# Masked cross-attention with residual, followed by a mixture-of-experts feed-forward layer

A Trainium2 kernel in raw Bass, and a series of changes to it. Each change is traced through the code, then its result is given.

The kernel runs five engine programs that are ordered only by counted semaphores. Over 32 batches, PE projects context thirds two batches ahead, computes score "units" for the next batch's row maxima, and computes scores and values for the current batch; ScalarE takes exponentials and high parts, GpSimd subtracts to get low parts, VectorE takes maxima and normalises, and sync moves rows and key parts. `ORDER`, built by `batch_order`, fixes one sequence of work items, and PE, ScalarE and VectorE each execute their own subsequence of it, while `kvin`, `cxp`, `kst`, `qs` and `qb` are double buffers. Afterwards the output projection, a second layer norm, top-6 expert choice and a loop over hidden tiles produce the result, with operands split into high and low parts.

## The inputs

The reference program's inputs, by name, type and shape:

~~~text
x: float32 [32, 56, 256]
ctx_2048: float32 [32, 1500, 256]
mask_BxS2_bf1: bool [32, 1500]
L0_xattn_Wq: float32 [256, 256]
L0_xattn_Wk: float32 [256, 64]
L0_xattn_Wv: float32 [256, 64]
L0_xattn_Wo: float32 [256, 256]
L0_ffn_gate_w: float32 [256, 32]
L0_ffn_wg: float32 [32, 256, 96]
L0_ffn_wu: float32 [32, 256, 96]
L0_ffn_wd: float32 [32, 96, 256]
L0_ffn_sg: float32 [256, 192]
L0_ffn_su: float32 [256, 192]
L0_ffn_sd: float32 [192, 256]
~~~

## The kernel

This version passes the check below. Parts that the changes do not touch are left out, as marked.

~~~python
from contextlib import ExitStack
import numpy as np
import concourse.bass as bass
from concourse import mybir
F32 = mybir.dt.float32
BF16 = mybir.dt.bfloat16
U8 = mybir.dt.uint8
F32R = mybir.dt.float32r
ALU = mybir.AluOpType
ACT = mybir.ActivationFunctionType
AX_X = mybir.AxisListType.X
B, NQ, D = 32, 56, 256
NK = 1500
G, J, DH = 4, 4, 16
H = G * J
T = B * NQ
NT = T // 128
BLK = 448
NBLK = T // BLK
TM = BLK // 4
NM = T // TM
E, TOPK, FE, FS = 32, 6, 96, 192
HID = E * FE + FS
NH = -(-HID // 128)
HP = NH * 128
EPS = 1e-5
THIRD = [(0, 512), (512, 512), (1024, NK - 1024)]
CHUNK = [(c, min(128, NK - c)) for c in range(0, NK, 128)]
NC = len(CHUNK)
QH = H * NQ
TQ = 2 * NQ
NU = 3 * 2 * G
def batch_order():
    cost = {"st": 36, "pv": 41, "kv": 64, "vt": 22, "last": 41, "mx": 15, "qb": 0, "o": 0, "cx": 0}
    work = []
    for c in range(NC):
        if c == NC - 1:
            work.append(("mx",))
        work.append(("st", c))
        if c == 0:
            work += [("last",), ("o", 0), ("vt", 2)]
        if c in (2, 3, 4):
            work.append(("o", c - 1))
        if c == 5:
            work.append(("qb",))
        if c in KV_STEPS:
            work.append(("kv", KV_STEPS.index(c), 0))
        if c:
            work.append(("pv", c - 1))
        if c in KV_STEPS:
            work.append(("kv", KV_STEPS.index(c), 1))
        if c + 1 in KV_STEPS:
            work.append(("cx", KV_STEPS.index(c + 1)))
        if c in (4, 8):
            work.append(("vt", c // 4 - 1))
    last = sum(cost[w[0]] for w in work) - UNITS_END
    order, done, n = [], 0, 0
    for w in work:
        order.append(w)
        done += cost[w[0]]
        burst = 0
        while n < NU and burst < UNITS_BURST and done >= UNITS_BEGIN + (last - UNITS_BEGIN) * n / (NU - 1):
            order.append(("u", n))
            n += 1
            burst += 1
    assert n == NU
    return order
UNITS_BEGIN, UNITS_END, UNITS_BURST = 80, 330, 2
KV_STEPS = (2, 6, 10)
ORDER = batch_order()
QBANDS = [0, 0, 0, 1, 1, 2]
NBAND = len(QBANDS)
BANDS = NBAND * DH
EXTRA = BANDS
MASKROW = EXTRA + 12
ROWS = MASKROW + 1
MASKED = -2.0 ** 100
PARTS = [(0, 0), (0, 1), (1, 0)]
VSTEPS = [1, 2, 4]
UP = list(range(16, 32)) * 2
CREDIT = 2
def _dram_in(nc, name, shape, dt):
    return nc.dram_tensor(name, shape, dt, kind="ExternalInput").ap()
def build(nc, x_nat, x_tr, ctx_tr, mask, w_q, w_kv, w_o, gate_w, w_moe, c_ident, c_identb, c_krows,
          c_qrows, c_sel, out_tr):
    ctx = ExitStack()
    with ctx:
        def sb(name, shape, dt, scope=ctx):
            return scope.enter_context(nc.sbuf_tensor(name, shape, dt))
        def sem(name):
            return ctx.enter_context(nc.semaphore(name))
# ... lines 92 to 118 left out
        kst = [kst0, sb("kst1", [ROWS, G, NK], BF16, att)]
        kvf = [sb(f"kvf{p}", [128, 512], F32, att) for p in range(2)]
        kparts = [sb(f"kparts{p}", [64, 3, 512], BF16, att) for p in range(2)]
        kres = sb("kres", [64, 512], F32, att)
        vaug = [sb(f"vaug{p}", [128, NC, G, 32], F32, att) for p in range(2)]
        probs = [sb(f"probs{p}", [128, QH], F32, att) for p in range(2)]
        qs = [sb(f"qs{p}", [ROWS, QH], BF16, att) for p in range(2)]
        qb = [sb(f"qb{p}", [ROWS, QH], BF16, att) for p in range(2)]
        zero = sb("zero", [ROWS, 1], BF16, att)
        maxp = sb("maxp", [TQ, 2 * G, 3], F32, att)
        nmax = sb("nmax", [TQ, 2 * G], F32, att)
        nres = sb("nres", [TQ, 2 * G], F32, att)
        nparts = sb("nparts", [TQ, 2 * G, 3], BF16, att)
        maskin = probs[0][:, :].bitcast(U8)[0:B, 0:NK]
        maskb = probs[1][:, :].bitcast(BF16)[0:B, 0:NK]
        qf = [sb(f"qf{p}", [128, BLK], F32, att) for p in range(2)]
        qres = sb("qres", [128, BLK], F32, att)
        ssum, srec = (qf[p][:, 0:224] for p in range(2))
# ... lines 137 to 165 left out
        stp = [ctx.enter_context(nc.psum_tensor(f"stp{p}", [128, 2, 512], F32)) for p in range(2)]
        sbk = [ctx.enter_context(nc.psum_tensor(f"sbk{p}", [128, 512], F32)) for p in range(2)]
        obk = ctx.enter_context(nc.psum_tensor("obk", [128, 512], F32))
        misc = ctx.enter_context(nc.psum_tensor("misc", [128, 512], F32))
        sbkb = sbk[0][:, :].bitcast(BF16)
        qbank = [stp[0][:, 0, :], stp[0][:, 1, :], stp[1][:, 0, :], stp[1][:, 1, :]]
        k_parts = nc.dram_tensor("k_parts", (2, 3, DH * G, NK), BF16, kind="Internal").ap()
        q_parts = nc.dram_tensor("q_parts", (2, 128, 3, T), BF16, kind="Internal").ap()
        mask_bias = nc.dram_tensor("mask_bias", (B, NK), BF16, kind="Internal").ap()
        x_in = sem("x_in")
        wkv_in = sem("wkv_in")
        wq_in = sem("wq_in")
        small_in = sem("small_in")
        resid_in = sem("resid_in")
        mask_in = sem("mask_in")
        rows_in = sem("rows_in")
        mask_cut = sem("mask_cut")
        mask_out = sem("mask_out")
        ones_set = sem("ones_set")
        vec = sem("vec")
        var_done = sem("var_done")
        std_done = sem("std_done")
        xn_done = sem("xn_done")
        xt_ready = sem("xt_ready")
        xt_done = sem("xt_done")
# ... lines 191 to 224 left out
        x2T_done = sem("x2T_done")
        x2_cut = sem("x2_cut")
        lg_ready = sem("lg_ready")
        score_done = sem("score_done")
        chosen_done = sem("chosen_done")
        cp_step = sem("cp_step")
        ct_ready = sem("ct_ready")
        ct_done = sem("ct_done")
        sel_in = sem("sel_in")
        NWP = 4
        WP = [(n * NH // NWP, (n + 1) * NH // NWP) for n in range(NWP)]
        w_in = [sem(f"w_in{n}") for n in range(NWP)]
        gu_ready = sem("gu_ready")
# ... lines 238 to 245 left out
        def first_batch(part):
            part(-2, -1, 0, kv=True)
        def over_batches(eng, part):
            part(-1, -1, 1, kv=True, turn=True)
            part(-1, -1, 1, nxt=True)
            part(0, 0, 0, now=True, nxt=True, turn=True, kv=True)
            part(1, 0, 1, now=True, nxt=True, turn=True, kv=True, end=True)
            with eng.Fori(1, B // 2 - 1) as i:
                for p in range(2):
                    part(2 * i + p, i, p, now=True, nxt=True, turn=True, kv=True, end=True)
            part(B - 2, B // 2 - 1, 0, now=True, nxt=True, turn=True, end=True)
            part(B - 1, B // 2 - 1, 1, now=True, end=True)
            part(B, B // 2, 0, end=True)
        def included(now, nxt, turn, kv, end):
            has = {"st": now, "pv": now, "u": nxt, "qb": nxt, "mx": nxt, "kv": kv, "cx": kv, "last": end, "o": end}
            return [w for w in ORDER if (turn if w == ("vt", 2) else kv if w[0] == "vt" else has[w[0]])]
        def turned_shares(t):
            bank = [stp[1][:, 1, :], stp[0][:, 0, :], sbk[0][:, :], sbk[1][:, :]][t]
            return bank.bitcast(BF16)[0:3 * E, 0:BLK]
        def wait_weights(eng, k):
            for n, (a, _) in enumerate(WP):
                if k == a:
                    eng.wait_ge(w_in[n], 16)
        def after(b, i, p, t):
            n = (t + 1) % 3
            k0, ks = THIRD[n]
            if n:
                return 3 * (b + 2) + n, kvin[p][:, :, k0:k0 + ks], cxp[(p + n) % 2], ks, None
            q = (p + 1) % 2
            return 3 * (b + 3), kvin[q][:, :, k0:k0 + ks], cxp[q], ks, (kvin_in[q], 16 * (i + 2 + p))
        @block.sync
        def _(sync):
            def load_kvin(p):
                sync.dma_start(kvin[p][:, :, :], ctx_tr[p].rearrange("(h p) k -> p h k", p=128)) \
                    .then_inc(kvin_in[p], 16)
# ... lines 281 to 285 left out
            sync.dma_start(wq[:, :, :], w_q.rearrange("(h p) n -> p h n", p=128)).then_inc(wq_in, 16)
            sync.dma_start(kst[0][EXTRA:MASKROW, :, :], c_krows).then_inc(rows_in, 16)
            load_kvin(1)
            sync.dma_start(qst[EXTRA:ROWS, :, :], c_qrows).then_inc(rows_in, 16)
            for dst, src in [(identb[:, :], c_identb), (wo[:, :, :], w_o),
                             (gate[:, :, :], gate_w.rearrange("(h p) n -> p h n", p=128))]:
                sync.dma_start(dst, src).then_inc(small_in, 16)
            sync.wait_ge(mask_cut, 1)
            sync.dma_start(mask_bias, maskb).then_inc(mask_out, 16)
            sync.wait_ge(mask_out, 16)
            def part(b, i, p, now=False, nxt=False, turn=False, kv=False, end=False):
                if now and kv:
                    load_ctx(b + 3, (p + 3) % 2)
                for t in range(3 if kv else 0):
                    k0, ks = THIRD[t]
                    k = 3 * (b + 2) + t
                    if t == 2 and turn and not now:
                        load_ctx(b + 3, (p + 3) % 2)
                    sync.wait_ge(k_cut, 3 * k + 3)
                    for a, z in [(0, 1), (1, 3)]:
                        if now and a == 1:
                            sync.wait_ge(st_ready, NC * b + 4 * t + 4)
                        sync.dma_start(k_parts[p, a:z, :, k0:k0 + ks].rearrange("n r k -> r n k"),
                                       kparts[(p + t) % 2][:, a:z, 0:ks]).then_inc(kw_done, 16)
                    sync.wait_ge(kw_done, 32 * (k + 1))
                    for band, m in [(0, 3), (3, 2), (5, 1)]:
                        sync.dma_start(kst[p][band * DH:(band + m) * DH, :, k0:k0 + ks],
                                       k_parts[p, 0:m, :, k0:k0 + ks].rearrange("n (d g) k -> (n d) g k", g=G)) \
                            .then_inc(kst_in[p][t], 16)
                    sync.dma_start(kst[p][MASKROW:ROWS, :, k0:k0 + ks],
                                   row(mask_bias, b + 2)[:, k0:k0 + ks].unsqueeze(1).to_broadcast([1, G, ks])) \
                        .then_inc(kst_in[p][t], 16)
            def row(a, r):
                return a[bass.ds(r, 1), :]
            def load_ctx(r, n):
                sync.wait_ge(cx_cut[1], 3 * (r - 1))
                src = ctx_tr[bass.ds(r, 1)].rearrange("o (h p) k -> p (o h) k", p=128)
                sync.dma_start(kvin[n][:, :, :], src).then_inc(kvin_in[n], 16)
            first_batch(part)
            for m in range(2):
                sync.wait_ge(q_cut, 3 * NBLK * (m + 1))
                sync.dma_start(q_parts[m], qparts[m]).then_inc(qw_done, 16)
            sync.wait_ge(qw_done, 32)
            sync.dma_start(kst[1][EXTRA:MASKROW, :, :], c_krows).then_inc(rows_in, 16)
            for m in range(2):
                for band, n in enumerate(QBANDS):
                    sync.dma_start(qst[band * DH:band * DH + DH, m * 8:m * 8 + 8, :],
                                   q_parts[m, :, n].rearrange("(d h) t -> d h t", h=8)).then_inc(qst_in, 16)
            over_batches(sync, part)
            sync.wait_ge(qs_done, B)
            sync.wait_ge(cx_cut[1], 3 * B + 1)
            sync.wait_ge(kvin_in[0], 16 * (B // 2 + 1))
            sync.wait_ge(kvin_in[1], 16 * (B // 2))
# ... lines 339 to 341 left out
            sync.wait_ge(st_ready, NC * (B - 1))
            sync.wait_ge(cx_cut[1], 3 * B + 1)
            sync.dma_start(resid[:, :, :], x_tr.rearrange("(h p) t -> p h t", p=128)).then_inc(resid_in, 16)
            sync.wait_ge(norm_step, 4 * B)
            sync.dma_start(sel[:, :], c_sel).then_inc(sel_in, 16)
            with sync.Fori(0, NBLK) as t:
                sync.wait_ge(out_done, t + 1)
                sync.dma_start(out_tr.rearrange("(h p) t -> p h t", p=128)[:, :, bass.ds(t * BLK, BLK)],
                               resid[:, :, bass.ds(t * BLK, BLK)]).then_inc(out_sent, 16)
            sync.wait_ge(out_sent, 16 * NBLK)
        @block.tensor
        def _(pe):
            def turn(src, n, banks, ready, before, base):
                pe.wait_ge(before, base + 2 * n + 2)
                if n >= 2:
# ... lines 357 to 362 left out
            def scores(b, p, c):
                k0, ks = CHUNK[c]
                if c == 0:
                    pe.wait_ge(qmax_done, b + 1)
                pe.wait_ge(exp_done, NC * b + c - 1 + CREDIT)
                for g in range(G):
                    mm = pe.matmul(stp[c % 2][0:ks, g // 2, (g % 2) * 224:(g % 2) * 224 + 224],
                                   kst[p][:, g, k0:k0 + ks], qb[p][:, g * 224:g * 224 + 224], start=True, stop=True)
                mm.then_inc(st_ready, 1)
# ... lines 372 to 383 left out
            def unit(b, i, n, u):
# ... lines 385 to 392 left out
                pe.matmul(sbk[u % 2][0:TQ, 0:ks], qs[n][:, q * TQ:q * TQ + TQ],
                          kst[n][:, q // 2, k0:k0 + ks], start=True, stop=True).then_inc(s_ready, 1)
            def project(b, p, t, h):
                k0, ks = THIRD[t]
                if h == 0:
                    if not isinstance(b, int) or b or t:
                        pe.wait_ge(v_done, 4 * b + (VSTEPS[t - 1] if t else 0))
                    pe.wait_ge(cx_cut[1], 3 * b + t + 1)
                for n, (a, z) in enumerate(PARTS):
                    mm = pe.matmul(misc[:, 0:ks], wkvp[a][:, h, :], cxp[(p + t) % 2][z][:, h, 0:ks],
                                   start=(h == 0 and n == 0), stop=(h == 1 and n == 2))
                if h == 1:
                    mm.then_inc(kv_ready, 1)
            def turn_v(b, p, t):
                pe.wait_ge(kv_out, 2 * (3 * b + t) + 2)
                for a in range(4):
                    ks = CHUNK[4 * t + a][1]
                    mm = pe.transpose(misc[0:ks, a * 128:a * 128 + 128],
                                      kvf[(p + t) % 2][:, a * 128:a * 128 + ks], ident[:, :])
                mm.then_inc(vt_ready, 1)
            def turn_max(b):
                pe.wait_ge(nmax_step, 5 * (b + 1))
                for q in range(2 * G):
                    mm = pe.transpose(sbkb[EXTRA:EXTRA + 3, q * TQ:q * TQ + TQ], nparts[:, q, :],
                                      identb[0:TQ, 0:TQ])
                mm.then_inc(nmaxT_ready, 1)
            def part(b, i, p, now=False, nxt=False, turn=False, kv=False, end=False):
                for w in included(now, nxt, turn, kv, end):
                    if w[0] == "st":
                        scores(b, p, w[1])
                    elif w[0] == "pv":
                        values(b, p, w[1])
                    elif w[0] == "u":
                        unit(b + 1, i + p, (p + 1) % 2, w[1])
                    elif w[0] == "kv":
                        project(b + 2, p, w[1], w[2])
                    elif w[0] == "vt" and w[1] == 2:
                        turn_v(b + 1, (p + 1) % 2, 2)
                    elif w[0] == "vt":
                        turn_v(b + 2, p, w[1])
                    elif w[0] == "mx":
                        turn_max(b + 1)
                    elif w[0] == "last":
                        values(b - 1, (p + 1) % 2, NC - 1)
# ... lines 437 to 439 left out
            for n in range(NT // 2):
                turn(xnat, n, sbk, xt_ready, xn_done, 0)
            pe.wait_ge(xt_done, NT // 2)
            pe.wait_ge(wq_in, 16)
            for m in range(2):
                for t in range(NBLK):
                    if m:
                        pe.wait_ge(q_out, 2 * (NBLK * (m - 1) + t + 1))
                    for h in range(2):
                        mm = pe.matmul(qbank[t][:, 0:BLK], wq[:, h, m * 128:m * 128 + 128],
                                       xnT[:, h, bass.ds(t * BLK, BLK)], start=(h == 0), stop=(h == 1))
                    mm.then_inc(q_ready, 1)
            pe.wait_ge(q_out, 4 * NBLK)
            pe.wait_ge(small_in, 48)
            pe.wait_ge(rows_in, 48)
            over_batches(pe, part)
            def project_out(t):
                for h in range(2):
                    if t:
                        pe.wait_ge(res_done, 2 * t - 1 + h)
                    for j in range(J):
                        mm = pe.matmul(stp[0][:, h, 0:BLK], wo[:, j, h * 128:h * 128 + 128],
                                       attn[:, j, t * BLK:t * BLK + BLK], start=(j == 0), stop=(j == J - 1))
                    mm.then_inc(y_ready, 1)
# ... lines 464 to 482 left out
            def route(t):
                pe.wait_ge(x2T_done, 2 * (t + 1))
                for a in range(4):
                    for h in range(2):
                        n = 4 * t + a
                        mm = pe.matmul(stp[1][0:TM, 0, n * E:n * E + E], x2T[t % 2][:, h, a * TM:a * TM + TM],
                                       gate[:, h, :], start=(h == 0), stop=(h == 1))
                mm.then_inc(lg_ready, 1)
            def turn_shares(t):
                pe.wait_ge(cp_step, 5 * (t + 1))
                for a in range(4):
                    mm = pe.transpose(turned_shares(t)[:, a * TM:a * TM + TM], cparts[:, 4 * t + a, :],
                                      identb[0:TM, 0:TM])
                mm.then_inc(ct_ready, 1)
            pe.wait_ge(norm_step, 4 * B)
            project_out(0)
# ... lines 499 to 512 left out
            route(3)
            pe.wait_ge(res_done, 2 * NBLK)
            pe.wait_ge(x1_done, 2 * NBLK)
            for t in range(NBLK):
                turn_shares(t)
            pe.wait_ge(score_done, 2)
            pe.wait_ge(ct_done, NBLK)
            pe.wait_ge(sel_in, 16)
            pe.wait_ge(x2_cut, NBLK)
            def down(s, k):
                pe.wait_ge(hid_step, 4 * s + 4)
# ... lines 524 to 529 left out
            def tiles(t, first):
                for k in range(NH):
                    s = NH * t + k
                    if not (first and k < 2):
                        pe.wait_ge(hid_step, 4 * (s - 2) + 2)
                    pe.wait_ge(gu_cut[1], s + 1)
                    for o in range(2):
                        for h in range(2):
                            for n, (a, z) in enumerate(PARTS):
                                pe.matmul(stp[k % 2][:, o, 0:BLK], wgup[k % 2][a][:, 2 * o + h, :],
                                          x2p[z][:, h, bass.ds(t * BLK, BLK)],
                                          start=(h == 0 and n == 0), stop=(h == 1 and n == 2))
                    pe.matmul(sbk[k % 2][:, 0:BLK], sel[:, k * 128:k * 128 + 128], combine[:, bass.ds(t * BLK, BLK)],
                              start=True, stop=True).then_inc(gu_ready, 1)
                    if k == 2 and not first:
                        pe.wait_ge(out_done, t)
                    if not (first and k < 2):
                        down(s - 2, (k - 2) % NH)
# ... lines 548 to 550 left out
            for k in (NH - 2, NH - 1):
                down(NH * (NBLK - 1) + k, k)
        @block.scalar
        def _(act):
            act.wait_ge(ones_set, 1)
            for n in range(CREDIT):
                nc.scalar.activation(warm[:, n:n + 1], warm[:, n:n + 1], ACT.Exp).then_inc(exp_done, 1)
            act.wait_ge(var_done, 1)
            nc.scalar.activation(std[:, 0:NT], var[:, 0:NT], ACT.Sqrt).then_inc(std_done, 1)
            def take_v(b, p, t):
                act.wait_ge(vt_ready, 3 * b + t + 1)
                for a, z, ks in ([(0, 4, 128)] if t < 2 else [(0, 3, 128), (3, 4, CHUNK[-1][1])]):
                    nc.scalar.copy(vaug[p][0:ks, 4 * t + a:4 * t + z, :, 0:DH],
                                          misc[0:ks, :].rearrange("k (c w g d) -> k c w g d", w=2, g=G, d=DH)
                                          [:, a:z, 1]).then_inc(v_done, 1)
            def part(b, i, p, now=False, nxt=False, turn=False, kv=False, end=False):
                for w in included(now, nxt, turn, kv, end):
                    if w[0] == "st":
                        c = w[1]
                        ks = CHUNK[c][1]
                        act.wait_ge(st_ready, NC * b + c + 1)
                        nc.scalar.activation(probs[c % 2][0:ks, :].rearrange("k (a n) -> k a n", a=2),
                                             stp[c % 2][0:ks, :, 0:448], ACT.Exp).then_inc(exp_done, 1)
                    elif w[0] == "vt" and w[1] == 2:
                        take_v(b + 1, (p + 1) % 2, 2)
                    elif w[0] == "vt":
                        take_v(b + 2, p, w[1])
                    elif w[0] == "kv" and w[2] == 1:
                        t = w[1]
                        k = 3 * (b + 2) + t
                        n = (p + t) % 2
                        ts = THIRD[t][1]
                        act.wait_ge(kv_ready, k + 1)
                        if not isinstance(k, int) or k >= 2:
                            act.wait_ge(vt_ready, k - 1)
                            act.wait_ge(k_cut, 3 * (k - 1))
                            act.wait_ge(kw_done, 32 * (k - 1))
                        nc.scalar.copy(kparts[n][:, 0, 0:ts], misc[0:64, 0:ts]).then_inc(kv_out, 1)
                        nc.scalar.copy(kvf[n][:, 0:ts], misc[:, 0:ts]).then_inc(kv_out, 1)
                    elif w[0] == "cx":
                        k, src, dst, ks, load = after(b, i, p, w[1])
                        if load:
                            act.wait_ge(*load)
                        if not isinstance(k, int) or k >= 2:
                            act.wait_ge(kv_ready, k - 1)
                        nc.scalar.copy(dst[0][:, :, 0:ks], src).then_inc(cx_cut[0], 1)
            act.wait_ge(wkv_in, 32)
            nc.scalar.copy(wkvp[0][:, :, :], wkv[:, :, :]).then_inc(wkv_cut[0], 1)
            act.wait_ge(kvin_in[0], 16)
            nc.scalar.copy(cxp[0][0][:, :, :], kvin[0][:, :, 0:512]).then_inc(cx_cut[0], 1)
            act.wait_ge(ones_set, 4)
            first_batch(part)
            for n in range(NT // 2):
                act.wait_ge(xt_ready, n + 1)
                nc.scalar.copy(xnT[:, :, n * 256:n * 256 + 256],
                               sbk[n % 2][:, :].rearrange("p (h t) -> p h t", h=2)).then_inc(xt_done, 1)
            for k in range(2 * NBLK):
                m, t = divmod(k, NBLK)
                act.wait_ge(q_ready, k + 1)
                nc.scalar.mul(qparts[m][:, 0, t * BLK:t * BLK + BLK], qbank[t][:, 0:BLK], DH ** -0.5) \
# ... lines 611 to 615 left out
            def take_x1(t):
                act.wait_ge(x1t_ready, t + 1)
                for a in range(2):
                    nc.scalar.copy(x1nat[:, 4 * t + 2 * a:4 * t + 2 * a + 2, :],
                                   sbk[a][0:TM, :].rearrange("p (a d) -> p a d", a=2)).then_inc(x1_done, 1)
            def root(t):
                c = slice(4 * t, 4 * t + 4)
                act.wait_ge(var_done, t + 2)
                nc.scalar.activation(std[0:TM, c], var[0:TM, c], ACT.Sqrt).then_inc(std_done, 1)
            def take_x2(t):
                act.wait_ge(x2t_ready, t + 1)
# ... lines 627 to 634 left out
            def take_scores(t, z):
                act.wait_ge(lg_ready, z)
                nc.scalar.activation(score[:, 4 * t:4 * z, 0:E],
                                     stp[1][0:TM, 0, 4 * t * E:4 * z * E].rearrange("p (n e) -> p n e", e=E),
                                     ACT.Sigmoid).then_inc(score_done, 1)
            def take_shares(t):
                act.wait_ge(ct_ready, t + 1)
                nc.scalar.copy(combine[0:3 * E, t * BLK:t * BLK + BLK], turned_shares(t)).then_inc(ct_done, 1)
            def cut_gu(k):
                nc.scalar.copy(wgup[k % 2][0][:, :, :], wmoe[:, k, 0:4, :]).then_inc(gu_cut[0], 1)
            def cut_d(k):
                nc.scalar.copy(wdp[k % 2][0][:, :, :], wmoe[:, k, 4:6, :]).then_inc(d_cut[0], 1)
# ... lines 647 to 665 left out
            def tiles(t, first):
                for k in range(NH):
                    act.wait_ge(gu_ready, NH * t + k + 1)
                    nc.scalar.activation(silu[k % 2][:, :], stp[k % 2][:, 0, 0:BLK], ACT.Silu).then_inc(silu_done, 1)
                    if first:
                        wait_weights(act, k + 2)
                    cut_gu((k + 2) % NH)
                    if not (first and k == 0):
                        cut_d((k - 1) % NH)
            tiles(0, True)
            with act.Fori(1, NBLK) as t:
                tiles(t, False)
            act.wait_ge(down_done, NH * NBLK - 2)
            cut_d(NH - 1)
        @block.gpsimd
        def _(pool):
            nc.gpsimd.memset(warm[:, :], 0.0).then_inc(ones_set, 1)
            nc.gpsimd.memset(zero[:, :], 0.0).then_inc(ones_set, 1)
            for n in range(2):
                nc.gpsimd.memset(vaug[n][:, :, :, DH:32], 1.0).then_inc(ones_set, 1)
            def take_q(b, p):
                nc.gpsimd.tensor_tensor(qs[p][:, :].rearrange("r (h q) -> r h q", h=H), qst[:, :, bass.ds(b * NQ, NQ)],
                                        zero[:, :].unsqueeze(2).to_broadcast([ROWS, H, NQ]), ALU.add) \
                    .then_inc(qs_done, 1)
            def part(b, i, p, now=False, nxt=False, turn=False, kv=False, end=False):
                for t in range(3 if kv else 0):
                    k, src, dst, ks, _ = after(b, i, p, t)
                    pool.wait_ge(cx_cut[0], k + 1)
                    nc.gpsimd.tensor_tensor(dst[1][:, :, 0:ks], src, dst[0][:, :, 0:ks], ALU.subtract) \
                        .then_inc(cx_cut[1], 1)
                    k = 3 * (b + 2) + t
                    n = (p + t) % 2
                    ts = THIRD[t][1]
                    pool.wait_ge(kv_out, 2 * k + 2)
                    if not (isinstance(k, int) and k == 0):
                        pool.wait_ge(k_cut, 3 * k)
                    nc.gpsimd.tensor_tensor(kres[:, 0:ts], kvf[n][0:64, 0:ts], kparts[n][:, 0, 0:ts],
                                            ALU.subtract).then_inc(k_cut, 1)
                    nc.gpsimd.tensor_tensor(kparts[n][:, 1, 0:ts], kvf[n][0:64, 0:ts], kparts[n][:, 0, 0:ts],
                                            ALU.subtract).then_inc(k_cut, 1)
                    pool.wait_ge(k_cut, 3 * k + 2)
                    nc.gpsimd.tensor_tensor(kparts[n][:, 2, 0:ts], kres[:, 0:ts], kparts[n][:, 1, 0:ts],
                                            ALU.subtract).then_inc(k_cut, 1)
                    if now and t == 1:
                        pool.wait_ge(st_ready, NC * b + 1)
                        pool.wait_ge(qb_done, b + 1)
                        take_q(b + 2, p)
                if nxt and not now:
                    pool.wait_ge(ones_set, 4)
                    pool.wait_ge(rows_in, 48)
                    pool.wait_ge(qst_in, 16 * 2 * NBAND)
                    take_q(0, 0)
                    take_q(1, 1)
            pool.wait_ge(wkv_cut[0], 1)
            nc.gpsimd.tensor_tensor(wkvp[1][:, :, :], wkv[:, :, :], wkvp[0][:, :, :], ALU.subtract) \
                .then_inc(wkv_cut[1], 1)
            pool.wait_ge(cx_cut[0], 1)
            nc.gpsimd.tensor_tensor(cxp[0][1][:, :, :], kvin[0][:, :, 0:512], cxp[0][0][:, :, :], ALU.subtract) \
                .then_inc(cx_cut[1], 1)
            first_batch(part)
            over_batches(pool, part)
            def cut_x2(t):
                c = slice(t * BLK, t * BLK + BLK)
                pool.wait_ge(x2_high, 2 * (t + 1))
                nc.gpsimd.tensor_tensor(x2p[1][:, :, c], x2T[t % 2][:, :, :], x2p[0][:, :, c], ALU.subtract) \
                    .then_inc(x2_cut, 1)
            def cut_shares(t):
                n = slice(4 * t, 4 * t + 4)
                w = wrec[:, n].unsqueeze(2).to_broadcast([TM, 4, E])
                pool.wait_ge(chosen_done, t + 1)
                nc.gpsimd.tensor_tensor(share[:, n], chosen[:, n], w, ALU.mult).then_inc(cp_step, 1)
                pool.wait_ge(cp_step, 5 * t + 1)
                nc.gpsimd.tensor_copy(cparts[:, n, 0:E], share[:, n]).then_inc(cp_step, 1)
                pool.wait_ge(cp_step, 5 * t + 2)
                nc.gpsimd.tensor_tensor(cres[:, n], share[:, n], cparts[:, n, 0:E], ALU.subtract).then_inc(cp_step, 1)
                pool.wait_ge(cp_step, 5 * t + 3)
                nc.gpsimd.tensor_copy(cparts[:, n, E:2 * E], cres[:, n]).then_inc(cp_step, 1)
                pool.wait_ge(cp_step, 5 * t + 4)
                nc.gpsimd.tensor_tensor(cparts[:, n, 2 * E:3 * E], cres[:, n], cparts[:, n, E:2 * E], ALU.subtract) \
                    .then_inc(cp_step, 1)
            def cut_gu(s, k):
                pool.wait_ge(gu_cut[0], s + 1)
                nc.gpsimd.tensor_tensor(wgup[k % 2][1][:, :, :], wmoe[:, k, 0:4, :], wgup[k % 2][0][:, :, :],
                                        ALU.subtract).then_inc(gu_cut[1], 1)
            def cut_d(s, k):
                pool.wait_ge(d_cut[0], s + 1)
                nc.gpsimd.tensor_tensor(wdp[k % 2][1][:, :, :], wmoe[:, k, 4:6, :], wdp[k % 2][0][:, :, :],
                                        ALU.subtract).then_inc(d_cut[1], 1)
            cut_x2(0)
            cut_x2(1)
            wait_weights(pool, 0)
            cut_gu(0, 0)
            cut_gu(1, 1)
            cut_x2(2)
            cut_shares(0)
            cut_x2(3)
            for t in range(1, NBLK):
                cut_shares(t)
            def tiles(t, first):
                for k in range(NH):
                    s = NH * t + k
                    if first:
                        wait_weights(pool, k + 2)
                    cut_gu(s + 2, (k + 2) % NH)
                    if not (first and k == 0):
                        cut_d(s - 1, (k - 1) % NH)
# ... lines 772 to 776 left out
        def _(dve):
            step = [0]
            def own(ins):
                ins.then_inc(vec, 1)
                step[0] += 1
                return step[0]
            dve.wait_ge(mask_in, 16)
            nc.vector.tensor_scalar(maskb, maskin, -1.0, -MASKED, ALU.add, ALU.mult) \
                .then_inc(mask_cut, 1)
            def layer_norm(x, rows, tiles, turn, done):
                c = slice(tiles[0], tiles[-1] + 1)
                r = slice(0, rows)
                for n in tiles:
                    last = own(nc.vector.bn_stats(stats[r, n, :], x[:, n, :]))
                dve.wait_ge(vec, last)
                for n in tiles:
                    last = own(nc.vector.bn_aggr(mv[r, n, :], stats[r, n, :]))
                dve.wait_ge(vec, last)
                nc.vector.tensor_scalar(var[r, c], mv[r, c, 1], EPS, None, ALU.add).then_inc(var_done, 1)
                dve.wait_ge(std_done, turn)
                dve.wait_ge(vec, own(nc.vector.reciprocal(rstd[r, c], std[r, c])))
                dve.wait_ge(vec, own(nc.vector.tensor_tensor(newt[r, c], rstd[r, c], rstd[r, c], ALU.mult)))
                dve.wait_ge(vec, own(nc.vector.tensor_tensor(newt[r, c], newt[r, c], var[r, c], ALU.mult)))
                dve.wait_ge(vec, own(nc.vector.tensor_scalar(newt[r, c], newt[r, c], -0.5, 1.5, ALU.mult, ALU.add)))
                dve.wait_ge(vec, own(nc.vector.tensor_tensor(rstd[r, c], rstd[r, c], newt[r, c], ALU.mult)))
                for n in tiles:
                    nc.vector.tensor_scalar(x[:, n, :], x[:, n, :], mv[r, n, 0:1], rstd[r, n:n + 1],
                                            ALU.subtract, ALU.mult).then_inc(done, 1)
            dve.wait_ge(x_in, 16)
            layer_norm(xnat, 128, range(NT), 1, xn_done)
            for k in range(2 * NBLK):
                m, t = divmod(k, NBLK)
                q = qparts[m][:, :, t * BLK:t * BLK + BLK]
                dve.wait_ge(q_out, 2 * (k + 1))
                nc.vector.tensor_tensor(qres[:, :], qf[k % 2][:, :], q[:, 0], ALU.subtract).then_inc(q_cut, 1)
                dve.wait_ge(q_cut, 3 * k + 1)
                nc.vector.tensor_copy(q[:, 1], qres[:, :]).then_inc(q_cut, 1)
                dve.wait_ge(q_cut, 3 * k + 2)
                nc.vector.tensor_tensor(q[:, 2], qres[:, :], q[:, 1], ALU.subtract).then_inc(q_cut, 1)
                dve.wait_ge(q_cut, 3 * k + 3)
            nc.vector.memset(nmax[:, :], 0.0).then_inc(o_done, 1)
# ... lines 818 to 836 left out
            def finish(b, n):
# ... lines 838 to 847 left out
                else:
                    o = attn[:, :, bass.ds(b * NQ, NQ)]
                    dve.wait_ge(norm_step, 4 * b + 3)
                    nc.vector.tensor_tensor(o, o, srec.rearrange("p (j q) -> p j q", j=J), ALU.mult) \
                        .then_inc(norm_step, 1)
            def part(b, i, p, now=False, nxt=False, turn=False, kv=False, end=False):
                bn = b + 1
                for w in included(now, nxt, turn, kv, end):
                    if w[0] == "u":
                        t, q = divmod(w[1], 2 * G)
                        dve.wait_ge(s_ready, NU * bn + w[1] + 1)
                        nc.vector.tensor_reduce(maxp[:, q, t:t + 1], sbk[w[1] % 2][0:TQ, 0:THIRD[t][1]], AX_X,
                                                ALU.max).then_inc(max_done, 1)
                    elif w[0] == "qb":
                        dve.wait_ge(qs_done, bn + 1)
                        if now:
                            dve.wait_ge(st_ready, NC * b + 1)
                        nc.vector.tensor_copy(qb[(p + 1) % 2][:, :], qs[(p + 1) % 2][:, :]).then_inc(qb_done, 1)
                    elif w[0] == "mx":
                        minus_max(bn, (p + 1) % 2)
                    elif w[0] == "o":
                        finish(b - 1, w[1])
# ... lines 870 to 873 left out
            def add_attention(t):
                for h in range(2):
                    dve.wait_ge(y_ready, 2 * t + h + 1)
                    r = resid[:, h, t * BLK:t * BLK + BLK]
                    nc.vector.tensor_tensor(r, r, stp[0][:, h, 0:BLK], ALU.add).then_inc(res_done, 1)
            def norm(t):
                dve.wait_ge(x1_done, 2 * (t + 1))
                layer_norm(x1nat, TM, range(4 * t, 4 * t + 4), t + 2, x2n_done)
            def choose(t):
                c = slice(4 * t, 4 * t + 4)
                dve.wait_ge(score_done, 1 if t < NBLK - 1 else 2)
                for n in range(4 * t, 4 * t + 4):
                    last = own(nc.vector.max(top8[:, n, :], score[:, n, :]))
                dve.wait_ge(vec, last)
                total = own(nc.vector.tensor_reduce(wsum[:, c], top8[:, c, 2:8], AX_X, ALU.add))
                for n in range(4 * t, 4 * t + 4):
                    last = own(nc.vector.match_replace(rest[:, n, :], top8[:, n, :], score[:, n, :], -1.0))
                dve.wait_ge(vec, total)
                total = own(nc.vector.tensor_scalar(wsum[:, c], wsum[:, c], 1e-20, None, ALU.add))
                dve.wait_ge(vec, total)
                total = own(nc.vector.reciprocal(wrec[:, c], wsum[:, c]))
                dve.wait_ge(vec, total)
                nc.vector.scalar_tensor_tensor(out=chosen[:, c, :], in0=rest[:, c, 0:E], scalar=0.0,
                                               in1=score[:, c, 0:E], op0=ALU.is_lt, op1=ALU.mult) \
                    .then_inc(chosen_done, 1)
            add_attention(0)
            add_attention(1)
            norm(0)
            add_attention(2)
            norm(1)
            add_attention(3)
            norm(2)
            norm(3)
            for t in range(NBLK):
                choose(t)
            def output(t):
                dve.wait_ge(down_done, NH * (t + 1))
                for h in range(2):
                    r = resid[:, h, bass.ds(t * BLK, BLK)]
                    ins = nc.vector.tensor_tensor(r, r, [obk, misc][h][:, 0:BLK], ALU.add)
                    if h == 0:
                        ins.then_inc(vec, 1)
                ins.then_inc(out_done, 1)
            def tiles(t, first):
                for k in range(NH):
                    s = NH * t + k
                    dve.wait_ge(silu_done, s + 1)
                    nc.vector.tensor_tensor(gated[:, :], silu[k % 2][:, :], stp[k % 2][:, 1, 0:BLK],
                                            ALU.mult).then_inc(hid_step, 1)
                    dve.wait_ge(hid_step, 4 * s + 1)
                    nc.vector.tensor_tensor(hid[:, :], gated[:, :], sbk[k % 2][:, 0:BLK], ALU.mult) \
                        .then_inc(hid_step, 1)
                    if not (first and k < 2):
                        dve.wait_ge(down_done, s - 1)
                    dve.wait_ge(hid_step, 4 * s + 2)
                    nc.vector.tensor_copy(hidp[k % 2][0][:, :], hid[:, :]).then_inc(hid_step, 1)
                    dve.wait_ge(hid_step, 4 * s + 3)
                    nc.vector.tensor_tensor(hidp[k % 2][1][:, :], hid[:, :], hidp[k % 2][0][:, :],
                                            ALU.subtract).then_inc(hid_step, 1)
                    if k == 1 and not first:
                        output(t - 1)
# ... lines 935 to 939 left out
def _bf16_parts(a):
    a = np.asarray(a, np.float64)
    parts = []
    for _ in range(3):
        h = a.astype(NP_BF16)
        parts.append(h)
        a = a - h.astype(np.float64)
    return parts
# ... lines 948 to 971 left out
def kernel(x, ctx_2048, mask_BxS2_bf1, L0_xattn_Wq, L0_xattn_Wk, L0_xattn_Wv, L0_xattn_Wo, L0_ffn_gate_w,
# ... lines 973 to 975 left out
    def f(a):
        return np.asarray(a)
    def wide(routed, shared):
        a = np.concatenate([f(routed).transpose(1, 0, 2).reshape(D, E * FE), f(shared)], 1)
        return np.pad(a, ((0, 0), (0, HP - HID)))
# ... lines 981 to 1002 left out
    out = nc.dram_tensor("out_tr", (D, T), F32, kind="ExternalOutput").ap()
# ... lines 1004 to 1007 left out
~~~

## The check

Each version is built for the chip and then run in the instruction-level simulator with its race detector on. The run must end, and the outputs must be finite and agree with the reference within bounds. A version can fail by a data race (a PSUM bank conflict among them), a semaphore race, a deadlock, NaN or inf, wrong values, a read of memory that it has not written, or a refusal by the build. The simulator fills memory that was never written with NaN and refuses most reads of bytes that still belong to an earlier tile.

## Change 1, to the kernel above

~~~diff
--- before.py
+++ after.py
@@ -49,8 +49,8 @@
             work.append(("pv", c - 1))
         if c in KV_STEPS:
             work.append(("kv", KV_STEPS.index(c), 1))
-        if c + 1 in KV_STEPS:
-            work.append(("cx", KV_STEPS.index(c + 1)))
+        if c - 1 in KV_STEPS:
+            work.append(("cx", KV_STEPS.index(c - 1)))
         if c in (4, 8):
             work.append(("vt", c // 4 - 1))
     last = sum(cost[w[0]] for w in work) - UNITS_END
@@ -299,8 +299,6 @@
                 for t in range(3 if kv else 0):
                     k0, ks = THIRD[t]
                     k = 3 * (b + 2) + t
-                    if t == 2 and turn and not now:
-                        load_ctx(b + 3, (p + 3) % 2)
                     sync.wait_ge(k_cut, 3 * k + 3)
                     for a, z in [(0, 1), (1, 3)]:
                         if now and a == 1:
@@ -315,6 +313,8 @@
                     sync.dma_start(kst[p][MASKROW:ROWS, :, k0:k0 + ks],
                                    row(mask_bias, b + 2)[:, k0:k0 + ks].unsqueeze(1).to_broadcast([1, G, ks])) \
                         .then_inc(kst_in[p][t], 16)
+                if kv and turn and not now:
+                    load_ctx(b + 3, (p + 3) % 2)
             def row(a, r):
                 return a[bass.ds(r, 1), :]
             def load_ctx(r, n):
@@ -689,10 +689,6 @@
                     .then_inc(qs_done, 1)
             def part(b, i, p, now=False, nxt=False, turn=False, kv=False, end=False):
                 for t in range(3 if kv else 0):
-                    k, src, dst, ks, _ = after(b, i, p, t)
-                    pool.wait_ge(cx_cut[0], k + 1)
-                    nc.gpsimd.tensor_tensor(dst[1][:, :, 0:ks], src, dst[0][:, :, 0:ks], ALU.subtract) \
-                        .then_inc(cx_cut[1], 1)
                     k = 3 * (b + 2) + t
                     n = (p + t) % 2
                     ts = THIRD[t][1]
@@ -706,6 +702,10 @@
                     pool.wait_ge(k_cut, 3 * k + 2)
                     nc.gpsimd.tensor_tensor(kparts[n][:, 2, 0:ts], kres[:, 0:ts], kparts[n][:, 1, 0:ts],
                                             ALU.subtract).then_inc(k_cut, 1)
+                    k, src, dst, ks, _ = after(b, i, p, t)
+                    pool.wait_ge(cx_cut[0], k + 1)
+                    nc.gpsimd.tensor_tensor(dst[1][:, :, 0:ks], src, dst[0][:, :, 0:ks], ALU.subtract) \
+                        .then_inc(cx_cut[1], 1)
                     if now and t == 1:
                         pool.wait_ge(st_ready, NC * b + 1)
                         pool.wait_ge(qb_done, b + 1)
~~~

The change puts each "cx" copy on ScalarE one step after its "kv" step instead of one before, moves GpSimd's matching subtract behind the `k_cut` steps, and moves the `load_ctx` of the `turn and not now` part behind its loop over `t`. Two things are to be checked: whether `project` always finds its `cx_cut[1]` count reachable without a cycle, and whether that `load_ctx` can issue without depending on the copy awaiting `kvin_in[0]`.

`project` of third `k` waits for `cx_cut[1]` at `k + 1`. With `KV_STEPS = (2, 6, 10)` the "kv" items stand at steps 2, 6 and 10, and the "cx" items now stand at 3, 7 and 11. For third `k`, GpSimd waits for `kv_out` at `2 * k + 2`, makes three `k_cut` steps, and then subtracts third `k + 1`. ScalarE keeps the same order: two `kv_out` copies of `k`, then the copy of `k + 1`, which needs `kv_ready` at `k`. Every one of these waits names work earlier in `ORDER`, and the copy made at step 3 precedes the `project` at step 6. No circle forms.

The moved call is `load_ctx(2, 0)`, in `part(-1, -1, 1, kv=True, turn=True)`. Sync reaches it after `k_cut` 12, 15 and 18. Count 18 belongs to third 5 and needs `kv_out` 12, which ScalarE raises at step 10. The copy that awaits `kvin_in[0]` at 32 is at step 11, and GpSimd's wait for it stands behind the `k_cut` steps. The load's own wait, `cx_cut[1]` at 3, is met in `first_batch`. The load therefore issues first and releases the copy.

Verdict: it passes the check.

Result: the version passed the check.

## Change 2, to the kernel above

This one passes the check and is taken as given; a later change starts from it.

~~~diff
--- before.py
+++ after.py
@@ -39,9 +39,9 @@
         work.append(("st", c))
         if c == 0:
             work += [("last",), ("o", 0), ("vt", 2)]
-        if c in (2, 3, 4):
-            work.append(("o", c - 1))
-        if c == 5:
+        if c in END_STEPS:
+            work.append(("o", END_STEPS.index(c) + 1))
+        if c == COPY_STEP:
             work.append(("qb",))
         if c in KV_STEPS:
             work.append(("kv", KV_STEPS.index(c), 0))
@@ -65,8 +65,9 @@
             burst += 1
     assert n == NU
     return order
-UNITS_BEGIN, UNITS_END, UNITS_BURST = 80, 330, 2
-KV_STEPS = (2, 6, 10)
+UNITS_BEGIN, UNITS_END, UNITS_BURST = 80, 250, 2
+KV_STEPS = (2,6,10)
+END_STEPS, COPY_STEP = (2, 3, 4), 5
 ORDER = batch_order()
 QBANDS = [0, 0, 0, 1, 1, 2]
 NBAND = len(QBANDS)
@@ -299,8 +300,8 @@
                 for t in range(3 if kv else 0):
                     k0, ks = THIRD[t]
                     k = 3 * (b + 2) + t
-                    if t == 2 and turn and not now:
-                        load_ctx(b + 3, (p + 3) % 2)
+                    if isinstance(b, int) and b == -2 and t == 2:
+                        load_ctx(2, 0)
                     sync.wait_ge(k_cut, 3 * k + 3)
                     for a, z in [(0, 1), (1, 3)]:
                         if now and a == 1:
@@ -325,9 +326,9 @@
             for m in range(2):
                 sync.wait_ge(q_cut, 3 * NBLK * (m + 1))
                 sync.dma_start(q_parts[m], qparts[m]).then_inc(qw_done, 16)
-            sync.wait_ge(qw_done, 32)
-            sync.dma_start(kst[1][EXTRA:MASKROW, :, :], c_krows).then_inc(rows_in, 16)
-            for m in range(2):
+                sync.wait_ge(qw_done, 16 * (m + 1))
+                if m == 1:
+                    sync.dma_start(kst[1][EXTRA:MASKROW, :, :], c_krows).then_inc(rows_in, 16)
                 for band, n in enumerate(QBANDS):
                     sync.dma_start(qst[band * DH:band * DH + DH, m * 8:m * 8 + 8, :],
                                    q_parts[m, :, n].rearrange("(d h) t -> d h t", h=8)).then_inc(qst_in, 16)
@@ -417,6 +418,8 @@
                                       identb[0:TQ, 0:TQ])
                 mm.then_inc(nmaxT_ready, 1)
             def part(b, i, p, now=False, nxt=False, turn=False, kv=False, end=False):
+                if nxt and not now:
+                    pe.wait_ge(rows_in, 48)
                 for w in included(now, nxt, turn, kv, end):
                     if w[0] == "st":
                         scores(b, p, w[1])
@@ -451,7 +454,6 @@
                     mm.then_inc(q_ready, 1)
             pe.wait_ge(q_out, 4 * NBLK)
             pe.wait_ge(small_in, 48)
-            pe.wait_ge(rows_in, 48)
             over_batches(pe, part)
             def project_out(t):
                 for h in range(2):
@@ -555,8 +557,6 @@
             act.wait_ge(ones_set, 1)
             for n in range(CREDIT):
                 nc.scalar.activation(warm[:, n:n + 1], warm[:, n:n + 1], ACT.Exp).then_inc(exp_done, 1)
-            act.wait_ge(var_done, 1)
-            nc.scalar.activation(std[:, 0:NT], var[:, 0:NT], ACT.Sqrt).then_inc(std_done, 1)
             def take_v(b, p, t):
                 act.wait_ge(vt_ready, 3 * b + t + 1)
                 for a, z, ks in ([(0, 4, 128)] if t < 2 else [(0, 3, 128), (3, 4, CHUNK[-1][1])]):
@@ -598,6 +598,8 @@
             nc.scalar.copy(wkvp[0][:, :, :], wkv[:, :, :]).then_inc(wkv_cut[0], 1)
             act.wait_ge(kvin_in[0], 16)
             nc.scalar.copy(cxp[0][0][:, :, :], kvin[0][:, :, 0:512]).then_inc(cx_cut[0], 1)
+            act.wait_ge(var_done, 1)
+            nc.scalar.activation(std[:, 0:NT], var[:, 0:NT], ACT.Sqrt).then_inc(std_done, 1)
             act.wait_ge(ones_set, 4)
             first_batch(part)
             for n in range(NT // 2):
@@ -693,6 +695,12 @@
                     pool.wait_ge(cx_cut[0], k + 1)
                     nc.gpsimd.tensor_tensor(dst[1][:, :, 0:ks], src, dst[0][:, :, 0:ks], ALU.subtract) \
                         .then_inc(cx_cut[1], 1)
+                    if turn and not now and t == 2:
+                        pool.wait_ge(ones_set, 4)
+                        pool.wait_ge(rows_in, 48)
+                        pool.wait_ge(qst_in, 16 * 2 * NBAND)
+                        take_q(0, 0)
+                        take_q(1, 1)
                     k = 3 * (b + 2) + t
                     n = (p + t) % 2
                     ts = THIRD[t][1]
@@ -710,12 +718,6 @@
                         pool.wait_ge(st_ready, NC * b + 1)
                         pool.wait_ge(qb_done, b + 1)
                         take_q(b + 2, p)
-                if nxt and not now:
-                    pool.wait_ge(ones_set, 4)
-                    pool.wait_ge(rows_in, 48)
-                    pool.wait_ge(qst_in, 16 * 2 * NBAND)
-                    take_q(0, 0)
-                    take_q(1, 1)
             pool.wait_ge(wkv_cut[0], 1)
             nc.gpsimd.tensor_tensor(wkvp[1][:, :, :], wkv[:, :, :], wkvp[0][:, :, :], ALU.subtract) \
                 .then_inc(wkv_cut[1], 1)
~~~

## Change 3, on top of change 2

This one passes the check and is taken as given; a later change starts from it.

~~~diff
--- before.py
+++ after.py
@@ -65,9 +65,9 @@
             burst += 1
     assert n == NU
     return order
-UNITS_BEGIN, UNITS_END, UNITS_BURST = 80, 250, 2
+UNITS_BEGIN, UNITS_END, UNITS_BURST = 80, 280, 2
 KV_STEPS = (2,6,10)
-END_STEPS, COPY_STEP = (2, 3, 4), 5
+END_STEPS, COPY_STEP = (1, 2, 3), 8
 ORDER = batch_order()
 QBANDS = [0, 0, 0, 1, 1, 2]
 NBAND = len(QBANDS)
@@ -125,7 +125,8 @@
         probs = [sb(f"probs{p}", [128, QH], F32, att) for p in range(2)]
         qs = [sb(f"qs{p}", [ROWS, QH], BF16, att) for p in range(2)]
         qb = [sb(f"qb{p}", [ROWS, QH], BF16, att) for p in range(2)]
-        zero = sb("zero", [ROWS, 1], BF16, att)
+        alive = sb("alive", [ROWS, B], F32, att)
+        some = sb("some", [B, 1], F32, att)
         maxp = sb("maxp", [TQ, 2 * G, 3], F32, att)
         nmax = sb("nmax", [TQ, 2 * G], F32, att)
         nres = sb("nres", [TQ, 2 * G], F32, att)
@@ -173,6 +174,7 @@
         k_parts = nc.dram_tensor("k_parts", (2, 3, DH * G, NK), BF16, kind="Internal").ap()
         q_parts = nc.dram_tensor("q_parts", (2, 128, 3, T), BF16, kind="Internal").ap()
         mask_bias = nc.dram_tensor("mask_bias", (B, NK), BF16, kind="Internal").ap()
+        alive_row = nc.dram_tensor("alive_row", (B, 1), F32, kind="Internal").ap()
         x_in = sem("x_in")
         wkv_in = sem("wkv_in")
         wq_in = sem("wq_in")
@@ -182,6 +184,7 @@
         rows_in = sem("rows_in")
         mask_cut = sem("mask_cut")
         mask_out = sem("mask_out")
+        alive_in = sem("alive_in")
         ones_set = sem("ones_set")
         vec = sem("vec")
         var_done = sem("var_done")
@@ -291,9 +294,13 @@
             for dst, src in [(identb[:, :], c_identb), (wo[:, :, :], w_o),
                              (gate[:, :, :], gate_w.rearrange("(h p) n -> p h n", p=128))]:
                 sync.dma_start(dst, src).then_inc(small_in, 16)
-            sync.wait_ge(mask_cut, 1)
+            sync.wait_ge(mask_cut, 3)
             sync.dma_start(mask_bias, maskb).then_inc(mask_out, 16)
-            sync.wait_ge(mask_out, 16)
+            sync.dma_start(alive_row, some[:, :]).then_inc(mask_out, 16)
+            sync.wait_ge(mask_out, 32)
+            sync.wait_ge(ones_set, 2)
+            sync.dma_start(alive[0:MASKROW, :], alive_row.rearrange("b o -> o b").to_broadcast([MASKROW, B])) \
+                .then_inc(alive_in, 16)
             def part(b, i, p, now=False, nxt=False, turn=False, kv=False, end=False):
                 if now and kv:
                     load_ctx(b + 3, (p + 3) % 2)
@@ -682,12 +689,12 @@
         @block.gpsimd
         def _(pool):
             nc.gpsimd.memset(warm[:, :], 0.0).then_inc(ones_set, 1)
-            nc.gpsimd.memset(zero[:, :], 0.0).then_inc(ones_set, 1)
+            nc.gpsimd.memset(alive[:, :], 1.0).then_inc(ones_set, 1)
             for n in range(2):
                 nc.gpsimd.memset(vaug[n][:, :, :, DH:32], 1.0).then_inc(ones_set, 1)
             def take_q(b, p):
                 nc.gpsimd.tensor_tensor(qs[p][:, :].rearrange("r (h q) -> r h q", h=H), qst[:, :, bass.ds(b * NQ, NQ)],
-                                        zero[:, :].unsqueeze(2).to_broadcast([ROWS, H, NQ]), ALU.add) \
+                                        alive[:, bass.ds(b, 1)].unsqueeze(2).to_broadcast([ROWS, H, NQ]), ALU.mult) \
                     .then_inc(qs_done, 1)
             def part(b, i, p, now=False, nxt=False, turn=False, kv=False, end=False):
                 for t in range(3 if kv else 0):
@@ -698,6 +705,7 @@
                     if turn and not now and t == 2:
                         pool.wait_ge(ones_set, 4)
                         pool.wait_ge(rows_in, 48)
+                        pool.wait_ge(alive_in, 16)
                         pool.wait_ge(qst_in, 16 * 2 * NBAND)
                         take_q(0, 0)
                         take_q(1, 1)
@@ -785,6 +793,10 @@
             dve.wait_ge(mask_in, 16)
             nc.vector.tensor_scalar(maskb, maskin, -1.0, -MASKED, ALU.add, ALU.mult) \
                 .then_inc(mask_cut, 1)
+            dve.wait_ge(mask_cut, 1)
+            nc.vector.tensor_reduce(some[:, :], maskb, AX_X, ALU.max).then_inc(mask_cut, 1)
+            dve.wait_ge(mask_cut, 2)
+            nc.vector.tensor_scalar(some[:, :], some[:, :], -1.0, None, ALU.is_ge).then_inc(mask_cut, 1)
             def layer_norm(x, rows, tiles, turn, done):
                 c = slice(tiles[0], tiles[-1] + 1)
                 r = slice(0, rows)
~~~

## Change 4, on top of change 3

~~~diff
--- before.py
+++ after.py
@@ -66,8 +66,8 @@
     assert n == NU
     return order
 UNITS_BEGIN, UNITS_END, UNITS_BURST = 80, 280, 2
-KV_STEPS = (2,6,10)
-END_STEPS, COPY_STEP = (1, 2, 3), 8
+KV_STEPS = (2, 6, 10)
+END_STEPS, COPY_STEP = (2, 3, 4), 5
 ORDER = batch_order()
 QBANDS = [0, 0, 0, 1, 1, 2]
 NBAND = len(QBANDS)
@@ -232,6 +232,7 @@
         score_done = sem("score_done")
         chosen_done = sem("chosen_done")
         cp_step = sem("cp_step")
+        cp_last = sem("cp_last")
         ct_ready = sem("ct_ready")
         ct_done = sem("ct_done")
         sel_in = sem("sel_in")
@@ -498,7 +499,10 @@
                                        gate[:, h, :], start=(h == 0), stop=(h == 1))
                 mm.then_inc(lg_ready, 1)
             def turn_shares(t):
-                pe.wait_ge(cp_step, 5 * (t + 1))
+                if t < NBLK - 1:
+                    pe.wait_ge(cp_step, 5 * (t + 1))
+                else:
+                    pe.wait_ge(cp_last, 5)
                 for a in range(4):
                     mm = pe.transpose(turned_shares(t)[:, a * TM:a * TM + TM], cparts[:, 4 * t + a, :],
                                       identb[0:TM, 0:TM])
@@ -769,7 +773,7 @@
             cut_x2(2)
             cut_shares(0)
             cut_x2(3)
-            for t in range(1, NBLK):
+            for t in range(1, NBLK - 1):
                 cut_shares(t)
             def tiles(t, first):
                 for k in range(NH):
@@ -920,6 +924,19 @@
             norm(3)
             for t in range(NBLK):
                 choose(t)
+            n = slice(4 * (NBLK - 1), NM)
+            w = wrec[:, n].unsqueeze(2).to_broadcast([TM, 4, E])
+            dve.wait_ge(chosen_done, NBLK)
+            nc.vector.tensor_tensor(share[:, n], chosen[:, n], w, ALU.mult).then_inc(cp_last, 1)
+            dve.wait_ge(cp_last, 1)
+            nc.vector.tensor_copy(cparts[:, n, 0:E], share[:, n]).then_inc(cp_last, 1)
+            dve.wait_ge(cp_last, 2)
+            nc.vector.tensor_tensor(cres[:, n], share[:, n], cparts[:, n, 0:E], ALU.subtract).then_inc(cp_last, 1)
+            dve.wait_ge(cp_last, 3)
+            nc.vector.tensor_copy(cparts[:, n, E:2 * E], cres[:, n]).then_inc(cp_last, 1)
+            dve.wait_ge(cp_last, 4)
+            nc.vector.tensor_tensor(cparts[:, n, 2 * E:3 * E], cres[:, n], cparts[:, n, E:2 * E], ALU.subtract) \
+                .then_inc(cp_last, 1)
             def output(t):
                 dve.wait_ge(down_done, NH * (t + 1))
                 for h in range(2):
~~~

The change restores the earlier `END_STEPS` and `COPY_STEP` and moves the cutting of the last block's shares from GpSimd to VectorE, counted by a new semaphore `cp_last`. Two things are to be checked: whether each VectorE step reads `chosen`, `wrec`, `share`, `cparts` and `cres` only after the writes it needs complete, and whether every wait that covers the last block follows `cp_last` rather than an unreachable `cp_step` count.

`choose(3)` waits on `vec` for the reciprocal that writes `wrec` before it issues the instruction writing `chosen`, and that instruction raises `chosen_done` to 4. The new block waits for `chosen_done` at `NBLK`, which is 4. Its five instructions raise `cp_last` from 0 to 5, with waits at 1, 2, 3 and 4 between them, so `share`, the first part, `cres` and the second part are each complete before their readers start. The Trainium skill (VectorE: DVE Perf Modes) says that the drain alone does not make such a read safe; here the semaphore does. The slice is 12 to 15, while GpSimd's remaining calls cover 0 to 11. Every operand is ready and no slice is shared.

GpSimd runs `cut_shares` for `t` 0, 1 and 2, so `cp_step` ends at 15, and its own highest wait is 14. `turn_shares` waits for 5, 10 and 15, then for `cp_last` at 5. VectorE reaches the fifth step before `tiles`, waiting only for its own increments inside the block. `ct_ready` still gets four increments for `take_shares`, so every wait on the last block is reachable.

Verdict: it passes the check.

Result: the version passed the check.

## Change 5, to the kernel above

~~~diff
--- before.py
+++ after.py
@@ -315,6 +315,8 @@
                     sync.dma_start(kst[p][MASKROW:ROWS, :, k0:k0 + ks],
                                    row(mask_bias, b + 2)[:, k0:k0 + ks].unsqueeze(1).to_broadcast([1, G, ks])) \
                         .then_inc(kst_in[p][t], 16)
+                if kv and turn and not now:
+                    load_ctx(b + 3, (p + 3) % 2)
             def row(a, r):
                 return a[bass.ds(r, 1), :]
             def load_ctx(r, n):
~~~

The change adds a `load_ctx(b + 3, (p + 3) % 2)` call on the sync queue after the loop over `t` in the part with `kv` and `turn` but not `now`, keeping the call at `t == 2`. Two things are to be checked: whether no engine reads `kvin[0]` while a transfer into it is in flight, and whether each later `kvin_in[0]` wait value still corresponds to the row it stands for.

In `part(-1, -1, 1, kv=True, turn=True)` both calls are `load_ctx(2, 0)`, and each waits only for `cx_cut[1]` at 3. The first raises `kvin_in[0]` from 16 to 32, the second to 48. Sync reaches the second after `k_cut` 18, which GpSimd raises behind its subtract of third 6, so the reads of columns 0 to 511 are over. Next, in `part(0, 0, 0, ...)`, "cx" 0 on ScalarE reads `kvin[0]` from column 512 into `cxp[1][0]` as third 7. `after` gives it no load wait, and it waits only for `kv_ready` at 6. ScalarE's latest wait on `kvin_in[0]` was 32. Nothing orders this read against the second transfer's write, which is a data race.

The counts are also off. In `part(1, 0, 1, ...)` the copy for row 4 waits for `kvin_in[0]` at 48, which the repeated row 2 already supplies. That fault comes a part later, so the race is met first. The repeated transfer writes the same bytes, so the first overlap alone would change no value; the shifted count lets stale data be read.

Verdict: it fails with a data race.

Result: the version failed with a data race.

~~~text
RaceCondition: Single-core race (core 0)
READ(kvin0) without proper synchronization with prior op WRITE(kvin0) that updates kvin_in0 to 48, but this READ only waited on kvin_in0 >= 32. The prior op is SDMA packets on HWDGE queue of SP (qSPDynamicHW) engines 0,1,2,3,4,5,6,7,8,9,10,11,12,13,14,15 (#65 on engine 0).
Prior Instruction I-136 :  SP DMACopy wait:S[cx_low]>=3 out=[dt.float32@kvin0_set:[[3000, 128], [1500, 2], [1, 1500]]] in=[dt.float32@ctx_tr_set+768000:[[1500, 128], [192000, 2], [1, 1500]]] queue=qSPDynamicHW mode=Copy oob_is_err=True cce_op=AluOpType.bypass single_packet=False ant_dge_precooked=True  update:S[kvin_in0]+=16
Current Instruction I-3818 : ACT TensorCopy wait:S[kv_ready]>=6 out=[dt.float32r@cxp10_set:[[1024, 128], [1, 1024]]] in=[dt.float32@kvin0_set+512:[[3000, 128], [1500, 2], [1, 512]]]  update:S[cx_high]++1
~~~
